# Attention schedule reordered in pairs of groups, and the LayerNorm and RMS reciprocal square roots moved to other engines and functions

A Trainium2 kernel in raw Bass, reviewed for correctness before it was run.

## The reference

~~~python
import numpy as np
import jax
import jax.numpy as jnp
def _softmax(x, axis=-1):
    return jax.nn.softmax(x, axis=axis)
def _gelu(x):
    return jax.nn.gelu(x, approximate=True)
def _silu(x):
    return jax.nn.silu(x)
def _sigmoid(x):
    return jax.nn.sigmoid(x)
def _layernorm(x, axis=-1, eps=1e-05):
    m = jnp.mean(x, axis=axis, keepdims=True)
    v = jnp.var(x, axis=axis, keepdims=True)
    return (x - m) / jnp.sqrt(v + eps)
def _scatter_add(tgt, idx, src, axis=0):
    return tgt.at[idx].add(src)
def _segment_sum(src, seg, n):
    return jax.ops.segment_sum(src, seg, n)
kernel_name = 'mk_vit_tower_d1_tok_img1024_r4_b8f14a'
def setup_inputs(seed: int=0):
    np.random.seed(seed)
    _w = jnp.asarray
    def _rec_inputs():
        import jax
        import jax.numpy as jnp
        _rk = jax.random.key(seed)
        x = -0.000222058 + 0.999998 * jax.random.normal(jax.random.fold_in(_rk, 1), (64, 3, 64, 64), jnp.float32)
        return x
    x = _rec_inputs()
    def _L0_tok_setup():
        import jax, jax.numpy as jnp
        import numpy as np
        IMG, PS, C, OUT = (64, 16, 3, 256)
        NP = IMG // PS
        IN_FEAT = C * PS * PS
        key = jax.random.key(seed)
        k1, k2, k3, k4 = jax.random.split(key, 4)
        x = jax.random.normal(k1, (128, C, IMG, IMG), dtype=jnp.float32)
        W = jax.random.normal(k2, (OUT, IN_FEAT), dtype=jnp.float32) / np.sqrt(IN_FEAT)
        b = jax.random.normal(k3, (OUT,), dtype=jnp.float32) * 0.01
        pos_emb = jax.random.normal(k4, (NP * NP, OUT), dtype=jnp.float32)
        return {'x': x, 'W': W, 'b': b, 'pos_emb': pos_emb}
    _L0_tok_all = _L0_tok_setup()
    _L0_tok_in = {k: v for k, v in _L0_tok_all.items() if k in ('W', 'b', 'pos_emb')}
    del _L0_tok_all
    def _L0_attn_setup():
        import jax, jax.numpy as jnp
        import numpy as np
        B, T, D = (2, 512, 256)
        H = 16
        HD = D // H
        DL = 128
        NR = 64
        EPS = 1.1920929e-07
        def _rms_norm(x, w):
            ms = jnp.mean(jnp.square(x), axis=-1, keepdims=True)
            return x * jax.lax.rsqrt(ms + EPS) * w
        key = jax.random.key(seed)
        ks = jax.random.split(key, 10)
        s = 0.02
        return {'x': jax.random.normal(ks[0], (B, T, D), dtype=jnp.float32), 'W_DQ': jax.random.normal(ks[1], (DL, HD), dtype=jnp.float32) * s, 'W_UQ': jax.random.normal(ks[2], (HD, DL), dtype=jnp.float32) * s, 'W_DKV': jax.random.normal(ks[3], (2 * DL, HD), dtype=jnp.float32) * s, 'W_UKV': jax.random.normal(ks[4], (2 * HD, 2 * DL), dtype=jnp.float32) * s, 'W_QR': jax.random.normal(ks[5], (NR, HD), dtype=jnp.float32) * s, 'W_KR': jax.random.normal(ks[6], (NR, HD), dtype=jnp.float32) * s, 'W_O': jax.random.normal(ks[7], (HD, HD), dtype=jnp.float32) * s, 'q_norm_w': jnp.ones((HD,), dtype=jnp.float32), 'k_norm_w': jnp.ones((HD,), dtype=jnp.float32)}
    _L0_attn_all = _L0_attn_setup()
    _L0_attn_in = {k: v for k, v in _L0_attn_all.items() if k in ('W_DQ', 'W_UQ', 'W_DKV', 'W_UKV', 'W_QR', 'W_KR', 'W_O', 'q_norm_w', 'k_norm_w')}
    del _L0_attn_all
    def _L0_ffn_setup():
        import jax, jax.numpy as jnp
        import numpy as np
        B, S, D, F, E = (4, 512, 256, 1024, 4)
        key = jax.random.key(seed)
        ks = jax.random.split(key, 8)
        sd = 1.0 / np.sqrt(D)
        sf = 1.0 / np.sqrt(F)
        return {'x': jax.random.normal(ks[0], (B, S, D), dtype=jnp.float32), 'W1': jax.random.uniform(ks[1], (E, D, F), jnp.float32, -sd, sd), 'b1': jax.random.uniform(ks[2], (E, F), jnp.float32, -sd, sd), 'W2': jax.random.uniform(ks[3], (E, F, D), jnp.float32, -sf, sf), 'b2': jax.random.uniform(ks[4], (E, D), jnp.float32, -sf, sf), 'Wu': jax.random.uniform(ks[5], (D, 1), jnp.float32, -sd, sd), 'bu': jax.random.uniform(ks[6], (1,), jnp.float32, -sd, sd)}
    _L0_ffn_all = _L0_ffn_setup()
    _L0_ffn_in = {k: v for k, v in _L0_ffn_all.items() if k in ('W1', 'b1', 'W2', 'b2', 'Wu', 'bu')}
    del _L0_ffn_all
    return {'x': x, 'L0_tok_W': _L0_tok_in['W'], 'L0_tok_b': _L0_tok_in['b'], 'L0_tok_pos_emb': _L0_tok_in['pos_emb'], 'L0_attn_W_DQ': _L0_attn_in['W_DQ'], 'L0_attn_W_UQ': _L0_attn_in['W_UQ'], 'L0_attn_W_DKV': _L0_attn_in['W_DKV'], 'L0_attn_W_UKV': _L0_attn_in['W_UKV'], 'L0_attn_W_QR': _L0_attn_in['W_QR'], 'L0_attn_W_KR': _L0_attn_in['W_KR'], 'L0_attn_W_O': _L0_attn_in['W_O'], 'L0_attn_q_norm_w': _L0_attn_in['q_norm_w'], 'L0_attn_k_norm_w': _L0_attn_in['k_norm_w'], 'L0_ffn_W1': _L0_ffn_in['W1'], 'L0_ffn_b1': _L0_ffn_in['b1'], 'L0_ffn_W2': _L0_ffn_in['W2'], 'L0_ffn_b2': _L0_ffn_in['b2'], 'L0_ffn_Wu': _L0_ffn_in['Wu'], 'L0_ffn_bu': _L0_ffn_in['bu']}
def reference(x, L0_tok_W, L0_tok_b, L0_tok_pos_emb, L0_attn_W_DQ, L0_attn_W_UQ, L0_attn_W_DKV, L0_attn_W_UKV, L0_attn_W_QR, L0_attn_W_KR, L0_attn_W_O, L0_attn_q_norm_w, L0_attn_k_norm_w, L0_ffn_W1, L0_ffn_b1, L0_ffn_W2, L0_ffn_b2, L0_ffn_Wu, L0_ffn_bu):
    import jax
    import jax.numpy as jnp
    def _L0_tok_ref(x, W, b, pos_emb):
        import jax, jax.numpy as jnp
        import numpy as np
        IMG, PS, C, OUT = (64, 16, 3, 256)
        NP = IMG // PS
        IN_FEAT = C * PS * PS
        B = x.shape[0]
        p = x.reshape(B, C, NP, PS, NP, PS).transpose(0, 1, 2, 4, 3, 5)
        p = p.transpose(0, 2, 3, 1, 4, 5)
        p = p.reshape(B, NP * NP, IN_FEAT)
        out = jnp.einsum('bnf,of->bno', p, W) + b + pos_emb
        return out
    def _L0_attn_ref(x, W_DQ, W_UQ, W_DKV, W_UKV, W_QR, W_KR, W_O, q_norm_w, k_norm_w):
        import jax, jax.numpy as jnp
        import numpy as np
        B, T, D = (2, 512, 256)
        H = 16
        HD = D // H
        DL = 128
        NR = 64
        EPS = 1.1920929e-07
        def _rms_norm(x, w):
            ms = jnp.mean(jnp.square(x), axis=-1, keepdims=True)
            return x * jax.lax.rsqrt(ms + EPS) * w
        b, t, d = x.shape
        scale = HD ** (-0.5)
        xh = x.reshape(b, t, H, HD).transpose(0, 2, 1, 3)
        c_q = jnp.einsum('bhtd,ld->bhtl', xh, W_DQ)
        q_c = jnp.einsum('bhtl,dl->bhtd', c_q, W_UQ)
        q_c_norm = _rms_norm(q_c, q_norm_w)
        q_r = jnp.einsum('bhtd,rd->bhtr', q_c_norm, W_QR)
        q = jnp.concatenate([q_c_norm, q_r], axis=-1)
        c_kv = jnp.einsum('bhtd,ld->bhtl', xh, W_DKV)
        kv = jnp.einsum('bhtl,dl->bhtd', c_kv, W_UKV)
        k_c, v_c = (kv[..., :HD], kv[..., HD:])
        k_c_norm = _rms_norm(k_c, k_norm_w)
        k_r = jnp.einsum('bhtd,rd->bhtr', xh, W_KR)
        k = jnp.concatenate([k_c_norm, k_r], axis=-1)
        scores = jnp.einsum('bhqd,bhkd->bhqk', q, k) * scale
        causal = jnp.triu(jnp.full((t, t), -jnp.inf, dtype=scores.dtype), k=1)
        attn = jax.nn.softmax(scores + causal, axis=-1)
        ctx = jnp.einsum('bhqk,bhkd->bhqd', attn, v_c)
        out = jnp.einsum('bhtd,od->bhto', ctx, W_O)
        return out.transpose(0, 2, 1, 3).reshape(b, t, d)
    def _L0_ffn_ref(x, W1, b1, W2, b2, Wu, bu):
        import jax, jax.numpy as jnp
        import numpy as np
        B, S, D, F, E = (4, 512, 256, 1024, 4)
        n_exp = W1.shape[0]
        seq = x.shape[1]
        u = jax.nn.sigmoid(jnp.einsum('bsd,do->bso', x, Wu) + bu)[..., 0]
        k = jnp.clip(jnp.ceil(u * n_exp), 1, n_exp).astype(jnp.int32)
        h = jax.nn.relu(jnp.einsum('bsd,edf->bsef', x, W1) + b1)
        y = jnp.einsum('bsef,efd->bsed', h, W2) + b2
        s_idx = jnp.arange(seq)
        out = jnp.zeros_like(x)
        for i in range(1, n_exp + 1):
            e_idx = (s_idx + i - 1) % n_exp
            y_i = jnp.take_along_axis(y, e_idx[None, :, None, None], axis=2)[:, :, 0, :]
            w = jnp.where(k >= i, u / i, 0.0)
            out = out + w[..., None] * y_i
        return out
    h = _L0_tok_ref(x, L0_tok_W, L0_tok_b, L0_tok_pos_emb)
    h = h + _L0_attn_ref(_layernorm(h, axis=-1), L0_attn_W_DQ, L0_attn_W_UQ, L0_attn_W_DKV, L0_attn_W_UKV, L0_attn_W_QR, L0_attn_W_KR, L0_attn_W_O, L0_attn_q_norm_w, L0_attn_k_norm_w)
    h = h + _L0_ffn_ref(_layernorm(h, axis=-1), L0_ffn_W1, L0_ffn_b1, L0_ffn_W2, L0_ffn_b2, L0_ffn_Wu, L0_ffn_bu)
    return h
_drawn_inputs = setup_inputs
def setup_inputs(seed=0):
    import zlib
    import numpy as np
    out = dict(_drawn_inputs(seed))
    spreads = {'L0_attn_q_norm_w': (1.0, 0.6), 'L0_attn_k_norm_w': (1.0, 0.6)}
    factors = {'L0_tok_b': 7.655,
     'L0_attn_W_DQ': 8.0,
     'L0_attn_W_UQ': 8.0,
     'L0_attn_W_DKV': 8.0,
     'L0_attn_W_UKV': 8.0,
     'L0_attn_W_QR': 8.0,
     'L0_attn_W_KR': 8.0,
     'L0_attn_W_O': 8.0,
     'L0_ffn_b1': 8.0,
     'L0_ffn_b2': 7.837}
    for name, (base, spread) in spreads.items():
        noise = np.random.default_rng([zlib.crc32(name.encode()), seed]).standard_normal(out[name].shape)
        drawn = base * np.exp(spread * noise) if base else spread * noise
        out[name] = jnp.asarray(drawn.astype(out[name].dtype))
    for name, factor in factors.items():
        out[name] = (out[name] * factor).astype(out[name].dtype)
    return out
~~~

## The kernel before

This version passed the check below.

~~~python
from contextlib import ExitStack
import numpy as np
import concourse.bass as bass
from concourse import mybir
F32 = mybir.dt.float32
F32R = mybir.dt.float32r
BF16 = mybir.dt.bfloat16
FP16 = mybir.dt.float16
ALU = mybir.AluOpType
ACT = mybir.ActivationFunctionType
AXX = mybir.AxisListType.X
P = 128
D = 256
NC_ = D // P
H, HD = 16, 16
HC = P // HD
T = 16
IMGS = 64
TOK = IMGS * T
GROUPS = TOK // P
GI = P // T
HALF_GROUPS = GROUPS // 2
HT = TOK // 2
KF = 768 // P
E = 4
FF = 1024
FC = FF // P
CLS = 4
LN_EPS = 1e-5
RMS_EPS = 1.1920929e-07
SCALE = HD ** -0.5
MASKED = -1e30
LN3 = float(np.log(3.0))
PARTS = [(0, 0), (0, 1), (0, 2), (1, 0), (1, 1)]
THRESH = [None, -LN3, 0.0, LN3]
XR = 2
UNITS = [(0, 0), (1, 0), (0, 1), (1, 1), (2, 0), (2, 1), (3, 0), (3, 1)]
STAGES = 8
def attention_order():
    first, second = [], []
    for slot in range(STAGES + HALF_GROUPS - 1):
        first += [(slot - g, g) for g in range(HALF_GROUPS) if 0 <= slot - g < STAGES]
    start = {4: 0, 5: 2, 6: 6, 7: 8}
    for slot in range(2 * STAGES):
        second.append([(slot - at, g) for g, at in start.items() if 0 <= slot - at < STAGES])
    return first, second
FIRST, SECOND = attention_order()
ORDER = [("att", s, g) for s, g in FIRST]
_ffn = [(kind, n, fc) for n in range(len(UNITS)) for kind in ("layer1", "layer2") for fc in range(FC)]
for _slot, _items in enumerate(SECOND):
    _f = _ffn[2 * _slot:2 * _slot + 2]
    _a = [("att", s, g) for s, g in _items]
    ORDER += _a[:1] + _f[:1] + _a[1:2] + _f[1:] + _a[2:]
ORDER += _ffn[2 * len(SECOND):]
SPLIT = {8 + i: (i // 4, i % 4) for i in range(16)}
for _m, _n, _fc in ((4, 2, 0), (5, 3, 0), (6, 3, 4), (7, 4, 0)):
    for _q in range(4):
        SPLIT[ORDER.index(("layer2", _n, _fc + _q))] = (_m, _q)
SETUP = {}
_at = 0
for _n, _w in (("wdq", 128), ("wuq", 128), ("wdkv", 256), ("wuk", 256), ("wkr", 128), ("wqr", 128),
               ("wuv", 256), ("wo", 128), ("wk", 256), ("bias", 256)):
    SETUP[_n] = (_at, _at + _w)
    _at += _w
SETUP_W = _at
KEEP = {}
_at = 0
for _n, _w in (("pos", 256), ("wq", 256), ("wu", 256), ("b1", 32), ("bu", 1), ("ident", 128),
               ("block", HC), ("causal", T), ("eps", 2)):
    KEEP[_n] = (_at, _at + _w)
    _at += _w
KEEP_W = _at
def build(nc, x, wtok, setup, keep, w1, w2, b2, out, h2s, ws):
    with ExitStack() as ctx:
        def sb(name, shape, dt=F32):
            return ctx.enter_context(nc.sbuf_tensor(name, shape, dt))
        def sem(name):
            return ctx.enter_context(nc.semaphore(name))
        keep_sb = sb("keep_sb", [P, KEEP_W])
        raw = sb("raw", [P, 2048])
        xt = sb("xt", [P, XR, KF, P])
        wtok_sb = sb("wtok_sb", [P, KF, D])
        wbd = sb("wbd", [P, 4, P])
        b2_sb = sb("b2_sb", [P, E, D])
        w1h = [sb(f"w1h{i}", [P, NC_, FF], F32R) for i in range(2)]
        w1l = [sb(f"w1l{i}", [P, NC_, FF], F32R) for i in range(2)]
        w2h = [sb(f"w2h{i}", [P, FC, D], F32R) for i in range(2)]
        w2l = [sb(f"w2l{i}", [P, FC, D], F32R) for i in range(2)]
        hid_h = sb("hid_h", [P, FC, HT], F32R)
        hid_l = sb("hid_l", [P, FC, HT], F32R)
        hid = sb("hid", [P, 2, HT])
        x2t_h = sb("x2t_h", [P, NC_, 2, HT], F32R)
        x2t_l = sb("x2t_l", [P, NC_, 2, HT], F32R)
        acc = sb("acc", [P, 2 * CLS, D])
        wcls = sb("wcls", [P, 2 * CLS, 4])
        hres = sb("hres", [P, 4, D])
        nk = sb("nk", [P, 4, 2, D])
        normed, kbuf = nk[:, :, 0, :], nk[:, :, 1, :]
        tbuf = sb("tbuf", [P, 4, 2, P])
        u_sb = tbuf[:, 3, :, :]
        wqk = keep_sb[:, KEEP["wq"][0]:KEEP["wq"][1]]
        sp16 = sb("sp16", [P, 4, 2, 2, P], FP16)
        kt3 = sb("kt3", [P, 4, 3, 2, P], BF16)
        v3 = sb("v3", [P, 4, 3, H, HD + 1], BF16)
        bd = sb("bd", [P, 2, 4, HC, P], FP16)
        bnst = sb("bnst", [P, 4, 6])
        mv = sb("mv", [P, 2 * GROUPS, 2])
        rstd = sb("rstd", [P, 2 * GROUPS])
        ssq = sb("ssq", [P, 4, 2 * H])
        rinv = sb("rinv", [P, 4, 2 * H])
        mx = sb("mx", [P, 4, 2 * GI])
        rsum = sb("rsum", [P, 4, H])
        zr = sb("zr", [P, GROUPS])
        zt = sb("zt", [P, GROUPS])
        ez = sb("ez", [P, GROUPS])
        uu = sb("uu", [P, GROUPS])
        wmix = sb("wmix", [P, GROUPS, 4])
        def kp(name):
            a, b = KEEP[name]
            return keep_sb[:, a:b]
        def st(name, rows=P):
            a, b = SETUP[name]
            return raw[0:rows, a:b]
        psum = ctx.enter_context(nc.psum_tensor("psum", [P, 8, 512], F32))
        bank = [psum[:, i, :] for i in range(8)]
        def pair(g):
            return (4, 6, 0, 2)[g] if g < HALF_GROUPS else 2 * (g % 2)
        def early(g):
            return bank[g] if g < HALF_GROUPS else bank[pair(g) + 1]
        def after(g):
            return bank[pair(g)]
        def proj_banks(g):
            return psum[:, pair(g):pair(g) + 2, :]
        ld_keep, ld_setup, ld_wtok, ld_b2 = sem("ld_keep"), sem("ld_setup"), sem("ld_wtok"), sem("ld_b2")
        ld_x = [sem(f"ld_x{i}") for i in range(XR)]
        ld_raw = [sem(f"ld_raw{i}") for i in range(4)]
        ld_acc = [sem(f"ld_acc{i}") for i in range(2)]
        st_h2 = [sem(f"st_h2{i}") for i in range(4)]
        st_w = sem("st_w")
        st_out = sem("st_out")
        setup_pe, setup_u, setup_done, ones_ready = sem("setup_pe"), sem("setup_u"), sem("setup_done"), sem("ones_ready")
        patch_done, hnt_done, proj_done, qkt_done = sem("patch_done"), sem("hnt_done"), sem("proj_done"), sem("qkt_done")
        score_done, pt_done, ctx_done, x2t_done = sem("score_done"), sem("pt_done"), sem("ctx_done"), sem("x2t_done")
        stats_ready, std_ready, hn_ready, hnt_ready = sem("stats_ready"), sem("std_ready"), sem("hn_ready"), sem("hnt_ready")
        sq_ready, va_ready, vrest_ready, v_ready = sem("sq_ready"), sem("va_ready"), sem("vrest_ready"), sem("v_ready")
        ssq_ready, rms_ready, qk_ready = sem("ssq_ready"), sem("rms_ready"), sem("qk_ready")
        qka_ready, krest_ready, k_ready = sem("qka_ready"), sem("krest_ready"), sem("k_ready")
        qbd_ready, pbd_ready = sem("qbd_ready"), sem("pbd_ready")
        s_ready, p_ready, pta_ready = sem("s_ready"), sem("p_ready"), sem("pta_ready")
        stats2_ready, std2_ready, x2_ready = sem("stats2_ready"), sem("std2_ready"), sem("x2_ready")
        x2th_ready, x2tl_ready = sem("x2th_ready"), sem("x2tl_ready")
        z_ready, ez_ready, wmix_ready = sem("z_ready"), sem("ez_ready"), sem("wmix_ready")
        wh_ready, wl_ready = sem("wh_ready"), sem("wl_ready")
        l1_done, hid_ready, hidl_ready = sem("l1_done"), sem("hid_ready"), sem("hidl_ready")
        l2_done, acc_ready = sem("l2_done"), sem("acc_ready")
        bias_ready = sem("bias_ready")
        dve_chain, pool_chain, act_chain = sem("dve_chain"), sem("pool_chain"), sem("act_chain")
        def wslots(m):
            s = (m // 2) % 2
            hi, lo = ((w2h, w2l) if m % 2 else (w1h, w1l))
            return (hi[s][:, :, :].rearrange("p a b -> p (a b)"), lo[s][:, :, :].rearrange("p a b -> p (a b)"))
        def wait_slot_free(eng, m):
            e = m // 2
            if e >= 2:
                n = UNITS.index((e - 2, 1))
                if m % 2 == 0:
                    eng.wait_ge(l1_done, FC * (n + 1))
                else:
                    eng.wait_ge(l2_done, 2 * (n + 1))
        bd_uses = [(s, g) for _, s, g in [i for i in ORDER if i[0] == "att"] if s in (3, 5)]
        def bd_slot(s, g):
            return bd_uses.index((s, g)) % 2
        def wait_bd_free(eng, s, g):
            k = bd_uses.index((s, g)) - 2
            if k >= 0:
                s0, g0 = bd_uses[k]
                eng.wait_ge(score_done if s0 == 3 else ctx_done, g0 + 1)
        block = ctx.enter_context(nc.Block())
        @block.sync
        def _(sp):
            def load_x(g):
                if g >= XR:
                    sp.wait_ge(patch_done, g - XR + 1)
                sp.dma_start(xt[:, g % XR, :, :], x[g]).then_inc(ld_x[g % XR], 16)
            def load_raw(m):
                e = m // 2
                for q in range(4):
                    if m == 0:
                        if q == 0:
                            sp.wait_ge(setup_done, 1)
                    else:
                        sp.wait_ge(wl_ready, 4 * (m - 1) + q + 1)
                    dst = raw[:, q * 512:(q + 1) * 512]
                    if m % 2 == 0:
                        c, f = q // 2, (q % 2) * 512
                        sp.dma_start(dst, w1[e][c * P:(c + 1) * P, f:f + 512]).then_inc(ld_raw[q], 16)
                    else:
                        sp.dma_start(dst.rearrange("p (c f) -> p c f", c=2),
                                     w2[e][2 * q * P:2 * (q + 1) * P, :].rearrange("(c p) f -> p c f", p=P)
                                     ).then_inc(ld_raw[q], 16)
            def load_acc(hf):
                for gg in range(4):
                    sp.wait_ge(st_h2[gg], 16 * (hf + 1))
                sp.wait_ge(st_w, 16 * (hf + 1))
                rows = h2s[hf * HT:(hf + 1) * HT, :].rearrange("(b j i) d -> j b i d", j=CLS, i=4)
                wrows = ws[hf * HT:(hf + 1) * HT, :].rearrange("(b j i) d -> j b i d", j=CLS, i=4)
                for j in range(CLS):
                    sp.dma_start(acc[:, hf * CLS + j, :], rows[j]).then_inc(ld_acc[hf], 16)
                    sp.dma_start(wcls[:, hf * CLS + j, :], wrows[j]).then_inc(ld_acc[hf], 16)
            sp.dma_start(keep_sb[:, :], keep).then_inc(ld_keep, 16)
            sp.dma_start(raw[:, 0:SETUP_W], setup).then_inc(ld_setup, 16)
            load_x(0)
            sp.dma_start(wtok_sb[:, :, :], wtok).then_inc(ld_wtok, 16)
            load_x(1)
            load_x(2)
            load_raw(0)
            load_x(3)
            load_raw(1)
            sp.dma_start(b2_sb[:, :, :].rearrange("p e d -> p (e d)"), b2).then_inc(ld_b2, 16)
            load_x(4)
            load_raw(2)
            load_x(5)
            load_raw(3)
            load_x(6)
            load_acc(0)
            load_x(7)
            load_acc(1)
            for m in range(4, 2 * E):
                load_raw(m)
            orow = out.rearrange("b (i j) d -> j b i d", j=CLS)
            for hf in range(2):
                n = UNITS.index((E - 1, hf))
                for j in range(CLS):
                    sp.wait_ge(acc_ready, 2 * n + j // 2 + 1)
                    sp.dma_start(orow[j, hf * 32:(hf + 1) * 32], acc[:, hf * CLS + j, :]).then_inc(st_out, 16)
            sp.wait_ge(st_out, 16 * 2 * CLS)
        @block.tensor
        def _(pe):
            ident = kp("ident")
            def mm(o, a, b, first, last, group=True):
                return pe.matmul(o, a, b, start=first, stop=last, skip_group_check=not group)
            def setup_products():
                pe.wait_ge(ld_keep, 16)
                pe.wait_ge(ld_setup, 16)
                for c in range(2):
                    r = mm(bank[5][:, c * P:(c + 1) * P], st("wuv", HD)[:, c * P:(c + 1) * P], st("wo", HD), True, True)
                r.then_inc(setup_pe, 1)
                mm(bank[4][:, 0:P], st("wdq"), st("wuq"), True, True)
                for c in range(2):
                    mm(bank[4][:, P:2 * P], st("wdkv")[:, c * P:(c + 1) * P], st("wuk")[:, c * P:(c + 1) * P], c == 0, c == 1)
                mm(bank[4][:, 2 * P:3 * P], st("wkr", 64), st("wqr", 64), True, True)
                pe.wait_ge(setup_u, 1)
                for c in range(2):
                    r = mm(bank[4][:, 3 * P:4 * P], st("wdkv")[:, c * P:(c + 1) * P], u_sb[:, c, :], c == 0, c == 1)
                r.then_inc(setup_pe, 1)
            def step(s, g):
                gg = g % 4
                if s == 0:
                    pe.wait_ge(ld_x[g % XR], 16 * (g // XR + 1))
                    if g == 0:
                        pe.wait_ge(ld_wtok, 16)
                    if g >= 4:
                        pe.wait_ge(qk_ready, g - 1)
                        pe.wait_ge(vrest_ready, g - 1)
                    for c in range(KF):
                        r = mm(early(g)[:, 0:D], xt[:, g % XR, c, :], wtok_sb[:, c, :], c == 0, c == KF - 1)
                    r.then_inc(patch_done, 1)
                elif s == 1:
                    pe.wait_ge(hn_ready, g + 1)
                    for c in range(NC_):
                        r = pe.transpose(early(g)[:, c * P:(c + 1) * P], normed[:, gg, c * P:(c + 1) * P], ident)
                    r.then_inc(hnt_done, 1)
                elif s == 2:
                    if g == 0:
                        pe.wait_ge(setup_done, 1)
                    pe.wait_ge(hnt_ready, g + 1)
                    if g >= 4:
                        pe.wait_ge(x2tl_ready, g - 1)
                    for c in range(NC_):
                        r = mm(proj_banks(g)[:, c, :], tbuf[:, gg, c, :],
                               wbd[:, :, :].rearrange("p a b -> p (a b)"), True, True)
                    r.then_inc(proj_done, 1)
                elif s == 3:
                    pe.wait_ge(qk_ready, g + 1)
                    pe.wait_ge(vrest_ready, g + 1)
                    for c in range(NC_):
                        pe.transpose(after(g)[:, c * P:(c + 1) * P], normed[:, gg, c * P:(c + 1) * P], ident)
                    for c in range(NC_):
                        r = pe.transpose(after(g)[:, (2 + c) * P:(3 + c) * P], kbuf[:, gg, c * P:(c + 1) * P], ident)
                    r.then_inc(qkt_done, 1)
                elif s == 4:
                    pe.wait_ge(qbd_ready, g + 1)
                    pe.wait_ge(k_ready, g + 1)
                    for c in range(NC_):
                        for b in range(GI):
                            o = (c * GI + b) * T
                            for n, (a, m) in enumerate(PARTS):
                                r = mm(after(g)[:, o:o + T], bd[:, bd_slot(3, g), 2 * a + c, b, :],
                                       kt3[:, gg, m, c, b * T:(b + 1) * T], n == 0, n == len(PARTS) - 1)
                    r.then_inc(score_done, 1)
                elif s == 5:
                    pe.wait_ge(p_ready, g + 1)
                    for c in range(NC_):
                        r = pe.transpose(after(g)[:, c * P:(c + 1) * P], kbuf[:, gg, c * P:(c + 1) * P], ident)
                    r.then_inc(pt_done, 1)
                elif s == 6:
                    pe.wait_ge(pbd_ready, g + 1)
                    pe.wait_ge(v_ready, g + 1)
                    for h in range(H):
                        c, hc = h // HC, h % HC
                        for n, (a, m) in enumerate(PARTS):
                            r = mm(after(g)[:, h * (HD + 1):(h + 1) * (HD + 1)], bd[:, bd_slot(5, g), 2 * a + c, hc, :],
                                   v3[:, gg, m, h, :], n == 0, n == len(PARTS) - 1)
                    r.then_inc(ctx_done, 1)
                else:
                    pe.wait_ge(x2_ready, g + 1)
                    for c in range(NC_):
                        r = pe.transpose(after(g)[:, c * P:(c + 1) * P], normed[:, gg, c * P:(c + 1) * P], ident)
                    r.then_inc(x2t_done, 1)
            def layer1(n, fc):
                e, hf = UNITS[n]
                k = n * FC + fc
                if fc == 0:
                    pe.wait_ge(wl_ready, 4 * (2 * e + 1))
                    pe.wait_ge(x2tl_ready, 4 * (hf + 1))
                if k >= 2:
                    pe.wait_ge(hid_ready, k - 1)
                f = slice(fc * P, (fc + 1) * P)
                ps = bank[4 + k % 2]
                for c in range(NC_):
                    mm(ps[:, :], w1h[e % 2][:, c, f], x2t_h[:, c, hf, :], c == 0, False)
                    mm(ps[:, :], w1h[e % 2][:, c, f], x2t_l[:, c, hf, :], False, False)
                    r = mm(ps[:, :], w1l[e % 2][:, c, f], x2t_h[:, c, hf, :], False, c == NC_ - 1)
                r.then_inc(l1_done, 1)
            def layer2(n, fc):
                e, hf = UNITS[n]
                if fc == 0:
                    pe.wait_ge(wl_ready, 4 * (2 * e + 2))
                    if n:
                        pe.wait_ge(acc_ready, 2 * n)
                pe.wait_ge(hidl_ready, n * FC + fc + 1)
                for j in range(CLS):
                    t = slice(j * P, (j + 1) * P)
                    o = bank[6 + j // 2][:, (j % 2) * D:(j % 2 + 1) * D]
                    mm(o, hid_h[:, fc, t], w2h[e % 2][:, fc, :], fc == 0 and j % 2 == 0, False, False)
                    mm(o, hid_h[:, fc, t], w2l[e % 2][:, fc, :], False, False, False)
                    r = mm(o, hid_l[:, fc, t], w2h[e % 2][:, fc, :], False, fc == FC - 1, False)
                    if fc == FC - 1 and j % 2:
                        r.then_inc(l2_done, 1)
            setup_products()
            for kind, a, b in ORDER:
                {"att": step, "layer1": layer1, "layer2": layer2}[kind](a, b)
        @block.scalar
        def _(act):
            chained = [0]
            def two(ap):
                return ap.rearrange("p (a b) -> p a b", a=2)
            def rsqrt(o, a, eps, ready):
                chained[0] += 1
                act.activation(o, a, ACT.Ln, bias=kp("eps")[:, eps:eps + 1]).then_inc(act_chain, 1)
                act.wait_ge(act_chain, chained[0])
                act.activation(o, o, ACT.Exp, scale=-0.5).then_inc(ready, 1)
            def step(s, g):
                gg = g % 4
                if s == 0:
                    if g == 0:
                        act.wait_ge(ld_keep, 16)
                    act.wait_ge(stats_ready, g + 1)
                    rsqrt(rstd[:, g:g + 1], mv[:, g, 1:2], 0, std_ready)
                elif s == 1:
                    act.wait_ge(hnt_done, g + 1)
                    act.activation(tbuf[:, gg, :, :], two(early(g)[:, 0:D]), ACT.Copy).then_inc(hnt_ready, 1)
                elif s == 2:
                    act.wait_ge(proj_done, g + 1)
                    ps = proj_banks(g)
                    act.activation(nk[:, gg, :, :].rearrange("p a (c f) -> p c a f", c=NC_),
                                   ps[:, :, 0:2 * P].rearrange("p c (a f) -> p c a f", a=2),
                                   ACT.Square).then_inc(sq_ready, 1)
                    if g == 0:
                        act.wait_ge(ones_ready, 1)
                    act.activation(v3[:, gg, 0, :, 0:HD].rearrange("p (c h) d -> p c h d", c=NC_),
                                   ps[:, :, 3 * P:4 * P].rearrange("p c (h d) -> p c h d", h=HC),
                                   ACT.Copy).then_inc(va_ready, 1)
                    act.wait_ge(ssq_ready, g + 1)
                    rsqrt(rinv[:, gg, :], ssq[:, gg, :], 1, rms_ready)
                elif s == 3:
                    act.wait_ge(qkt_done, g + 1)
                    act.activation(sp16[:, gg, 0, :, :], two(after(g)[:, 0:D]), ACT.Copy)
                    act.activation(kt3[:, gg, 0, :, :], two(after(g)[:, D:2 * D]), ACT.Copy).then_inc(qka_ready, 1)
                elif s == 4:
                    act.wait_ge(s_ready, g + 1)
                    act.activation(kbuf[:, gg, :], kbuf[:, gg, :], ACT.Exp).then_inc(p_ready, 1)
                elif s == 5:
                    act.wait_ge(pt_done, g + 1)
                    act.activation(sp16[:, gg, 0, :, :], two(after(g)[:, 0:D]), ACT.Copy).then_inc(pta_ready, 1)
                elif s == 6:
                    act.wait_ge(stats2_ready, g + 1)
                    rsqrt(rstd[:, GROUPS + g:GROUPS + g + 1], mv[:, GROUPS + g, 1:2], 0, std2_ready)
                    act.dma_start(h2s[g * P:(g + 1) * P, :], hres[:, gg, :]).then_inc(st_h2[gg], 16)
                elif s == 7:
                    act.wait_ge(x2t_done, g + 1)
                    for c in range(NC_):
                        r = act.activation(
                            x2t_h[:, c, g // 4, :].rearrange("p (j g b i) -> p g b j i", j=CLS, g=4, i=4)[:, gg],
                            after(g)[:, c * P:(c + 1) * P].rearrange("p (b j i) -> p b j i", j=CLS, i=4), ACT.Copy)
                    r.then_inc(x2th_ready, 1)
            def routing(hf):
                gs = slice(4 * hf, 4 * hf + 4)
                act.wait_ge(z_ready, hf + 1)
                act.activation(ez[:, gs], zt[:, gs], ACT.Exp, scale=-1.0).then_inc(ez_ready, 1)
                act.wait_ge(wmix_ready, hf + 1)
                act.dma_start(ws[hf * HT:(hf + 1) * HT, :].rearrange("(g p) i -> p g i", p=P),
                              wmix[:, gs, :]).then_inc(st_w, 16)
            def split_hi(m, quarter):
                act.wait_ge(ld_raw[quarter], 16 * (m + 1))
                wait_slot_free(act, m)
                f = slice(quarter * 512, (quarter + 1) * 512)
                act.activation(wslots(m)[0][:, f], raw[:, f], ACT.Copy).then_inc(wh_ready, 1)
            def hidden(n, fc):
                e, _ = UNITS[n]
                k = n * FC + fc
                act.wait_ge(l1_done, k + 1)
                if k >= 2:
                    act.wait_ge(hidl_ready, k - 1)
                b1 = kp("b1")[:, e * FC + fc:e * FC + fc + 1]
                act.activation(hid_h[:, fc, :], bank[4 + k % 2][:, :], ACT.Relu, bias=b1)
                act.activation(hid[:, k % 2, :], bank[4 + k % 2][:, :], ACT.Relu, bias=b1).then_inc(hid_ready, 1)
            for at, (kind, a, b) in enumerate(ORDER):
                if kind == "att":
                    step(a, b)
                elif kind == "layer1":
                    hidden(a, b)
                if at in SPLIT:
                    split_hi(*SPLIT[at])
                if kind == "att" and a == STAGES - 1 and b % 4 == 3:
                    routing(b // 4)
        @block.gpsimd
        def _(pool):
            chained = [0]
            def link(ins):
                chained[0] += 1
                ins.then_inc(pool_chain, 1)
                pool.wait_ge(pool_chain, chained[0])
            def step(s, g):
                gg = g % 4
                if s == 2:
                    pool.wait_ge(vrest_ready, g + 1)
                    rest = tbuf[:, gg, :, :].rearrange("p c (h d) -> p (c h) d", d=HD)
                    link(pool.tensor_copy(v3[:, gg, 1, :, 0:HD], rest))
                    pool.tensor_tensor(v3[:, gg, 2, :, 0:HD], rest, v3[:, gg, 1, :, 0:HD], ALU.subtract).then_inc(v_ready, 1)
                elif s == 3:
                    pool.wait_ge(krest_ready, g + 1)
                    rest = kbuf[:, gg, :].rearrange("p (c t) -> p c t", c=NC_)
                    link(pool.tensor_copy(kt3[:, gg, 1, :, :], rest))
                    pool.tensor_tensor(kt3[:, gg, 2, :, :], rest, kt3[:, gg, 1, :, :], ALU.subtract).then_inc(k_ready, 1)
            def split_lo(m, quarter):
                pool.wait_ge(wh_ready, 4 * m + quarter + 1)
                hi, lo = wslots(m)
                f = slice(quarter * 512, (quarter + 1) * 512)
                pool.tensor_tensor(lo[:, f], raw[:, f], hi[:, f].bitcast(F32), ALU.subtract).then_inc(wl_ready, 1)
            link(pool.memset(v3[:, :, :, :, :].rearrange("p a b h d -> p (a b h d)"), 0.0))
            pool.memset(v3[:, :, 0, :, HD:HD + 1], 1.0).then_inc(ones_ready, 1)
            for at, (kind, a, b) in enumerate(ORDER):
                if kind == "att":
                    step(a, b)
                if at in SPLIT:
                    split_lo(*SPLIT[at])
        @block.vector
        def _(dve):
            chained = [0]
            def link(ins):
                chained[0] += 1
                ins.then_inc(dve_chain, 1)
                dve.wait_ge(dve_chain, chained[0])
            def setup_weights():
                dve.wait_ge(setup_pe, 1)
                dve.tensor_copy(u_sb, bank[5][:, 0:2 * P].rearrange("p (a b) -> p a b", a=2)).then_inc(setup_u, 1)
                dve.wait_ge(ld_keep, 16)
                link(dve.tensor_tensor(kp("pos"), kp("pos"), st("bias"), ALU.add))
                dve.wait_ge(setup_pe, 2)
                link(dve.tensor_tensor(wbd[:, :, :].rearrange("p n (h d) -> p n h d", h=HC),
                                       bank[4][:, :].rearrange("p (n h d) -> p n h d", n=4, h=HC),
                                       kp("block").unsqueeze(1).unsqueeze(3).to_broadcast([P, 4, HC, HD]), ALU.mult))
                link(dve.scalar_tensor_tensor(wbd[:, 2, :], wbd[:, 2, :], HD ** 0.5 * SCALE, kp("wq")[:, 0:P],
                                              ALU.mult, ALU.mult))
                dve.scalar_tensor_tensor(wqk, kp("wq"), HD * SCALE, st("wk"), ALU.mult, ALU.mult).then_inc(setup_done, 1)
            def stats(gg, at):
                link(dve.bn_stats(bnst[:, gg, :], hres[:, gg, :]))
                return dve.bn_aggr(mv[:, at, :], bnst[:, gg, :])
            def normalise(g, at, std, ready):
                gg = g % 4
                dve.wait_ge(std, g + 1)
                dve.tensor_scalar(normed[:, gg, :], hres[:, gg, :], mv[:, at, 0:1], rstd[:, at:at + 1],
                                  ALU.subtract, ALU.mult).then_inc(ready, 1)
            def spread_queries(g):
                a = sp16[:, g % 4, :, :, :].rearrange("p s c (b q) -> p (s c) b q", q=T)
                for h in range(HC):
                    r = dve.tensor_scalar(bd[:, bd_slot(3, g), :, :, h * T:(h + 1) * T], a, kp("block")[:, h:h + 1], None, ALU.mult)
                r.then_inc(qbd_ready, 1)
            def spread_probabilities(g):
                a = sp16[:, g % 4, :, :, :].rearrange("p s c (h q) -> p (s c) h q", q=T)
                for b in range(GI):
                    r = dve.tensor_scalar(bd[:, bd_slot(5, g), :, :, b * T:(b + 1) * T], a, kp("block")[:, b:b + 1], None, ALU.mult)
                r.then_inc(pbd_ready, 1)
            def heads(ap):
                return ap.rearrange("p (h d) -> p h d", d=HD)
            def chunked_heads(ap):
                return ap.rearrange("p c (h d) -> p c h d", d=HD)
            def norm_qk(g):
                gg = g % 4
                ps = proj_banks(g)
                dve.wait_ge(rms_ready, g + 1)
                rb = rinv[:, gg, :].rearrange("p (a c h) -> p c a h", c=NC_, a=2).unsqueeze(4).to_broadcast(
                    [P, NC_, 2, HC, HD])
                qn = normed[:, gg, :].rearrange("p (c h d) -> p c h d", c=NC_, d=HD)
                kn = kbuf[:, gg, :].rearrange("p (c h d) -> p c h d", c=NC_, d=HD)
                kn2 = kbuf[:, gg, :].rearrange("p (c f) -> p c f", c=NC_)
                link(dve.tensor_tensor(kn, chunked_heads(ps[:, :, P:2 * P]), rb[:, :, 1], ALU.mult))
                dve.tensor_tensor(qn, chunked_heads(ps[:, :, 0:P]), rb[:, :, 0], ALU.mult)
                link(dve.tensor_tensor(kbuf[:, gg, :], kbuf[:, gg, :], wqk, ALU.mult))
                dve.tensor_tensor(kn2, kn2, ps[:, :, 2 * P:3 * P], ALU.add).then_inc(qk_ready, 1)
            def step(s, g):
                gg = g % 4
                if s == 0:
                    dve.wait_ge(patch_done, g + 1)
                    if g >= 4:
                        dve.wait_ge(st_h2[gg], 16)
                    link(dve.tensor_tensor(hres[:, gg, :], early(g)[:, 0:D], kp("pos"), ALU.add))
                    stats(gg, g).then_inc(stats_ready, 1)
                elif s == 2:
                    dve.wait_ge(sq_ready, g + 1)
                    dve.tensor_reduce(ssq[:, gg, :], nk[:, gg, :, :].rearrange("p a (h d) -> p (a h) d", d=HD),
                                      AXX, ALU.add).then_inc(ssq_ready, 1)
                    dve.wait_ge(va_ready, g + 1)
                    dve.tensor_tensor(chunked_heads(tbuf[:, gg, :, :]), chunked_heads(proj_banks(g)[:, :, 3 * P:4 * P]),
                                      v3[:, gg, 0, :, 0:HD].rearrange("p (c h) d -> p c h d", c=NC_),
                                      ALU.subtract).then_inc(vrest_ready, 1)
                elif s == 3:
                    dve.wait_ge(qka_ready, g + 1)
                    b2v = after(g)[:, :].rearrange("p (n c t) -> p n c t", n=2, c=NC_)
                    dve.tensor_tensor(kbuf[:, gg, :].rearrange("p (c t) -> p c t", c=NC_), b2v[:, 1], kt3[:, gg, 0, :, :],
                                      ALU.subtract).then_inc(krest_ready, 1)
                    link(dve.tensor_tensor(sp16[:, gg, 1, :, :], b2v[:, 0], sp16[:, gg, 0, :, :], ALU.subtract))
                    wait_bd_free(dve, s, g)
                    spread_queries(g)
                elif s == 4:
                    dve.wait_ge(score_done, g + 1)
                    sc = kbuf[:, gg, :].rearrange("p (a k) -> p a k", k=T)
                    link(dve.tensor_tensor(sc, after(g)[:, 0:D].rearrange("p (a k) -> p a k", k=T),
                                           kp("causal").unsqueeze(1).to_broadcast([P, 2 * GI, T]), ALU.add))
                    link(dve.tensor_reduce(mx[:, gg, :], sc, AXX, ALU.max))
                    dve.tensor_tensor(sc, sc, mx[:, gg, :].unsqueeze(2).to_broadcast([P, 2 * GI, T]),
                                      ALU.subtract).then_inc(s_ready, 1)
                elif s == 5:
                    dve.wait_ge(pta_ready, g + 1)
                    link(dve.tensor_tensor(sp16[:, gg, 1, :, :], after(g)[:, 0:D].rearrange("p (c t) -> p c t", c=NC_),
                                           sp16[:, gg, 0, :, :], ALU.subtract))
                    wait_bd_free(dve, s, g)
                    spread_probabilities(g)
                elif s == 6:
                    dve.wait_ge(ctx_done, g + 1)
                    cx = after(g)[:, 0:H * (HD + 1)].rearrange("p (h d) -> p h d", d=HD + 1)
                    link(dve.reciprocal(rsum[:, gg, :], cx[:, :, HD]))
                    link(dve.tensor_tensor(heads(kbuf[:, gg, :]), cx[:, :, 0:HD],
                                           rsum[:, gg, :].unsqueeze(2).to_broadcast([P, H, HD]), ALU.mult))
                    link(dve.tensor_tensor(hres[:, gg, :], hres[:, gg, :], kbuf[:, gg, :], ALU.add))
                    at = GROUPS + g
                    r = stats(gg, at)
                    r.then_inc(stats2_ready, 1)
                    dve.wait_ge(stats2_ready, g + 1)
                    dve.scalar_tensor_tensor(kbuf[:, gg, :], hres[:, gg, :], mv[:, at, 0:1], kp("wu"),
                                             ALU.subtract, ALU.mult, accum_out=zr[:, g:g + 1])
                elif s == 7:
                    dve.wait_ge(x2th_ready, g + 1)
                    for c in range(NC_):
                        def cols(t):
                            return t[:, c, g // 4, :].rearrange("p (j g b i) -> p g b j i", j=CLS, g=4, i=4)[:, gg]
                        r = dve.tensor_tensor(cols(x2t_l), after(g)[:, c * P:(c + 1) * P].rearrange(
                            "p (b j i) -> p b j i", j=CLS, i=4), cols(x2t_h).bitcast(F32), ALU.subtract)
                    r.then_inc(x2tl_ready, 1)
            def finish(s, g):
                if s == 0:
                    normalise(g, g, std_ready, hn_ready)
                elif s == 2:
                    norm_qk(g)
                elif s == 6:
                    normalise(g, GROUPS + g, std2_ready, x2_ready)
            def routing(hf):
                gs = slice(4 * hf, 4 * hf + 4)
                dve.wait_ge(x2_ready, 4 * (hf + 1))
                link(dve.tensor_tensor(zt[:, gs], zr[:, gs], rstd[:, GROUPS + 4 * hf:GROUPS + 4 * hf + 4], ALU.mult))
                dve.tensor_scalar(zt[:, gs], zt[:, gs], kp("bu"), None, ALU.add).then_inc(z_ready, 1)
                dve.wait_ge(ez_ready, hf + 1)
                link(dve.tensor_scalar(uu[:, gs], ez[:, gs], 1.0, None, ALU.add))
                link(dve.reciprocal(uu[:, gs], uu[:, gs]))
                for i in range(1, 4):
                    r = dve.tensor_scalar(wmix[:, gs, i], zt[:, gs], THRESH[i], 1.0 / (i + 1), ALU.is_gt, ALU.mult)
                link(r)
                for i in range(1, 4):
                    dve.tensor_tensor(wmix[:, gs, i], wmix[:, gs, i], uu[:, gs], ALU.mult)
                dve.tensor_copy(wmix[:, gs, 0], uu[:, gs]).then_inc(wmix_ready, 1)
            def hidden_lo(n, fc):
                k = n * FC + fc
                dve.wait_ge(hid_ready, k + 1)
                dve.tensor_tensor(hid_l[:, fc, :], hid[:, k % 2, :], hid_h[:, fc, :].bitcast(F32),
                                  ALU.subtract).then_inc(hidl_ready, 1)
            def weight(n, j):
                e, hf = UNITS[n]
                i = (e - j) % 4
                return wcls[:, hf * CLS + j, i:i + 1]
            def mix_bias(n):
                e, hf = UNITS[n]
                if e == 0:
                    dve.wait_ge(ld_acc[hf], 16 * 2 * CLS)
                    if hf == 0:
                        dve.wait_ge(ld_b2, 16)
                if n:
                    dve.wait_ge(acc_ready, 2 * n)
                for j in range(CLS):
                    a = acc[:, hf * CLS + j, :]
                    r = dve.scalar_tensor_tensor(a, b2_sb[:, e, :], weight(n, j), a, ALU.mult, ALU.add)
                r.then_inc(bias_ready, 1)
            def mix(n):
                _, hf = UNITS[n]
                dve.wait_ge(bias_ready, n + 1)
                for j in range(CLS):
                    if j % 2 == 0:
                        dve.wait_ge(l2_done, 2 * n + j // 2 + 1)
                    a = acc[:, hf * CLS + j, :]
                    r = dve.scalar_tensor_tensor(a, bank[6 + j // 2][:, (j % 2) * D:(j % 2 + 1) * D], weight(n, j), a,
                                                 ALU.mult, ALU.add)
                    if j % 2:
                        r.then_inc(acc_ready, 1)
            setup_weights()
            held = None
            for kind, a, b in ORDER:
                if held and kind == "att" and held[1] == b:
                    finish(*held)
                    held = None
                if kind == "att":
                    step(a, b)
                elif kind == "layer1":
                    if b == 0 and a:
                        mix(a - 1)
                    hidden_lo(a, b)
                elif b == FC - 2:
                    mix_bias(a)
                if held:
                    finish(*held)
                    held = None
                if kind == "att":
                    if a in (0, 2, 6):
                        held = (a, b)
                    if a == STAGES - 1 and b % 4 == 3:
                        routing(b // 4)
            mix(len(UNITS) - 1)
def kernel(**inputs):
    import concourse.bacc as bacc
    from concourse.bass_utils import run_bass_kernel_spmd
    a = {k: np.ascontiguousarray(v) for k, v in inputs.items()}
    x = a["x"].reshape(GROUPS, GI, 3, 4, 16, 4, 16)
    x = x.transpose(0, 2, 4, 6, 1, 5, 3).reshape(GROUPS, KF, P, P)
    x = np.ascontiguousarray(x.transpose(0, 2, 1, 3))
    wtok = np.ascontiguousarray(a["L0_tok_W"].reshape(D, KF, P).transpose(2, 1, 0))
    at = {k[len("L0_attn_"):]: v for k, v in a.items() if k.startswith("L0_attn_")}
    def chunks(w):
        return w.reshape(2, P, -1).transpose(1, 0, 2).reshape(P, -1)
    def rows(v):
        return np.broadcast_to(v.reshape(1, -1), (P, v.size))
    f32 = np.float32
    setup = np.zeros((P, SETUP_W), f32)
    keep = np.zeros((P, KEEP_W), f32)
    def put(t, where, name, v):
        s = where[name][0]
        t[:v.shape[0], s:s + v.shape[1]] = v
    put(setup, SETUP, "wdq", np.tile(at["W_DQ"], (1, HC)))
    put(setup, SETUP, "wuq", np.tile(at["W_UQ"].T, (1, HC)))
    put(setup, SETUP, "wdkv", chunks(np.tile(at["W_DKV"], (1, HC))))
    put(setup, SETUP, "wuk", chunks(np.tile(at["W_UKV"][:HD].T, (1, HC))))
    put(setup, SETUP, "wkr", np.tile(at["W_KR"], (1, HC)))
    put(setup, SETUP, "wqr", np.tile(at["W_QR"], (1, HC)))
    put(setup, SETUP, "wuv", at["W_UKV"][HD:])
    put(setup, SETUP, "wo", np.tile(at["W_O"].T, (1, HC)))
    put(setup, SETUP, "wk", rows(np.tile(at["k_norm_w"], H)))
    put(setup, SETUP, "bias", rows(a["L0_tok_b"]))
    put(keep, KEEP, "eps", np.broadcast_to(np.array([LN_EPS, HD * RMS_EPS], f32), (P, 2)))
    pos = a["L0_tok_pos_emb"].reshape(4, 4, D).transpose(1, 0, 2).reshape(T, D)
    put(keep, KEEP, "pos", np.tile(pos, (GI, 1)))
    put(keep, KEEP, "wq", rows(np.tile(at["q_norm_w"], H)))
    put(keep, KEEP, "wu", rows(a["L0_ffn_Wu"]))
    put(keep, KEEP, "b1", a["L0_ffn_b1"].reshape(E * FC, P).T)
    put(keep, KEEP, "bu", rows(a["L0_ffn_bu"]))
    part = np.arange(P)
    put(keep, KEEP, "ident", np.eye(P, dtype=f32))
    put(keep, KEEP, "block", (part[:, None] // T == np.arange(HC)[None]).astype(f32))
    order = np.arange(T)
    s_of = 4 * (order % 4) + order // 4
    put(keep, KEEP, "causal", np.where(s_of[None] <= s_of[part % T][:, None], 0.0, MASKED).astype(f32))
    b2 = rows(a["L0_ffn_b2"].reshape(-1))
    nc = bacc.Bacc("TRN2", target_bir_lowering=False, num_devices=1)
    arrays = {"x_t": x, "wtok_t": wtok, "setup": setup, "keep": keep, "w1": a["L0_ffn_W1"], "w2": a["L0_ffn_W2"],
              "b2_rows": np.ascontiguousarray(b2)}
    aps = [nc.dram_tensor(n, v.shape, mybir.dt.from_np(v.dtype), kind="ExternalInput").ap() for n, v in arrays.items()]
    out = nc.dram_tensor("out", (IMGS, T, D), F32, kind="ExternalOutput").ap()
    h2s = nc.dram_tensor("h2_rows", (TOK, D), F32, kind="Internal").ap()
    ws = nc.dram_tensor("mix_rows", (TOK, 4), F32, kind="Internal").ap()
    build(nc, *aps, out, h2s, ws)
    r = run_bass_kernel_spmd(nc, [arrays], core_ids=[0])
    return r.results[0]["out"]
~~~

## The change

The change runs the first four attention groups two abreast, and reorders the last four so the group further along no longer always goes first in its slot. It also takes the LayerNorm reciprocal square root off the scalar engine: the vector engine adds epsilon to the variance and GpSimd raises it to the power -0.5 from a constant column. The RMS norm becomes one `Sqrt` activation followed by a vector reciprocal. This replaces each chained `Ln`/`Exp` pair and shortens the scalar queue.

~~~diff
--- before.py
+++ after.py
@@ -37,11 +37,12 @@
 UNITS = [(0, 0), (1, 0), (0, 1), (1, 1), (2, 0), (2, 1), (3, 0), (3, 1)]
 STAGES = 8
 def attention_order():
     first, second = [], []
-    for slot in range(STAGES + HALF_GROUPS - 1):
-        first += [(slot - g, g) for g in range(HALF_GROUPS) if 0 <= slot - g < STAGES]
-    start = {4: 0, 5: 2, 6: 6, 7: 8}
+    start = {0: 0, 1: 0, 2: 1, 3: 1}
+    for slot in range(STAGES + 1):
+        first += [(slot - at, g) for g, at in start.items() if 0 <= slot - at < STAGES]
+    start = {5: 2, 4: 0, 7: 8, 6: 6}
     for slot in range(2 * STAGES):
         second.append([(slot - at, g) for g, at in start.items() if 0 <= slot - at < STAGES])
     return first, second
 FIRST, SECOND = attention_order()
@@ -65,9 +66,9 @@
 SETUP_W = _at
 KEEP = {}
 _at = 0
 for _n, _w in (("pos", 256), ("wq", 256), ("wu", 256), ("b1", 32), ("bu", 1), ("ident", 128),
-               ("block", HC), ("causal", T), ("eps", 2)):
+               ("block", HC), ("causal", T), ("eps", 1), ("power", 1)):
     KEEP[_n] = (_at, _at + _w)
     _at += _w
 KEEP_W = _at
 def build(nc, x, wtok, setup, keep, w1, w2, b2, out, h2s, ws):
@@ -153,9 +154,9 @@
         wh_ready, wl_ready = sem("wh_ready"), sem("wl_ready")
         l1_done, hid_ready, hidl_ready = sem("l1_done"), sem("hid_ready"), sem("hidl_ready")
         l2_done, acc_ready = sem("l2_done"), sem("acc_ready")
         bias_ready = sem("bias_ready")
-        dve_chain, pool_chain, act_chain = sem("dve_chain"), sem("pool_chain"), sem("act_chain")
+        dve_chain, pool_chain = sem("dve_chain"), sem("pool_chain")
         def wslots(m):
             s = (m // 2) % 2
             hi, lo = ((w2h, w2l) if m % 2 else (w1h, w1l))
             return (hi[s][:, :, :].rearrange("p a b -> p (a b)"), lo[s][:, :, :].rearrange("p a b -> p (a b)"))
@@ -351,24 +352,13 @@
             for kind, a, b in ORDER:
                 {"att": step, "layer1": layer1, "layer2": layer2}[kind](a, b)
         @block.scalar
         def _(act):
-            chained = [0]
             def two(ap):
                 return ap.rearrange("p (a b) -> p a b", a=2)
-            def rsqrt(o, a, eps, ready):
-                chained[0] += 1
-                act.activation(o, a, ACT.Ln, bias=kp("eps")[:, eps:eps + 1]).then_inc(act_chain, 1)
-                act.wait_ge(act_chain, chained[0])
-                act.activation(o, o, ACT.Exp, scale=-0.5).then_inc(ready, 1)
             def step(s, g):
                 gg = g % 4
-                if s == 0:
-                    if g == 0:
-                        act.wait_ge(ld_keep, 16)
-                    act.wait_ge(stats_ready, g + 1)
-                    rsqrt(rstd[:, g:g + 1], mv[:, g, 1:2], 0, std_ready)
-                elif s == 1:
+                if s == 1:
                     act.wait_ge(hnt_done, g + 1)
                     act.activation(tbuf[:, gg, :, :], two(early(g)[:, 0:D]), ACT.Copy).then_inc(hnt_ready, 1)
                 elif s == 2:
                     act.wait_ge(proj_done, g + 1)
@@ -381,9 +371,11 @@
                     act.activation(v3[:, gg, 0, :, 0:HD].rearrange("p (c h) d -> p c h d", c=NC_),
                                    ps[:, :, 3 * P:4 * P].rearrange("p c (h d) -> p c h d", h=HC),
                                    ACT.Copy).then_inc(va_ready, 1)
                     act.wait_ge(ssq_ready, g + 1)
-                    rsqrt(rinv[:, gg, :], ssq[:, gg, :], 1, rms_ready)
+                    if g == 0:
+                        act.wait_ge(ld_keep, 16)
+                    act.activation(rinv[:, gg, :], ssq[:, gg, :], ACT.Sqrt, bias=kp("eps")).then_inc(rms_ready, 1)
                 elif s == 3:
                     act.wait_ge(qkt_done, g + 1)
                     act.activation(sp16[:, gg, 0, :, :], two(after(g)[:, 0:D]), ACT.Copy)
                     act.activation(kt3[:, gg, 0, :, :], two(after(g)[:, D:2 * D]), ACT.Copy).then_inc(qka_ready, 1)
@@ -394,9 +386,8 @@
                     act.wait_ge(pt_done, g + 1)
                     act.activation(sp16[:, gg, 0, :, :], two(after(g)[:, 0:D]), ACT.Copy).then_inc(pta_ready, 1)
                 elif s == 6:
                     act.wait_ge(stats2_ready, g + 1)
-                    rsqrt(rstd[:, GROUPS + g:GROUPS + g + 1], mv[:, GROUPS + g, 1:2], 0, std2_ready)
                     act.dma_start(h2s[g * P:(g + 1) * P, :], hres[:, gg, :]).then_inc(st_h2[gg], 16)
                 elif s == 7:
                     act.wait_ge(x2t_done, g + 1)
                     for c in range(NC_):
@@ -442,9 +433,17 @@
                 ins.then_inc(pool_chain, 1)
                 pool.wait_ge(pool_chain, chained[0])
             def step(s, g):
                 gg = g % 4
-                if s == 2:
+                if s == 0:
+                    if g == 0:
+                        pool.wait_ge(ld_keep, 16)
+                    pool.wait_ge(stats_ready, g + 1)
+                    rsqrt(g, std_ready)
+                elif s == 6:
+                    pool.wait_ge(stats2_ready, g + 1)
+                    rsqrt(GROUPS + g, std2_ready)
+                elif s == 2:
                     pool.wait_ge(vrest_ready, g + 1)
                     rest = tbuf[:, gg, :, :].rearrange("p c (h d) -> p (c h) d", d=HD)
                     link(pool.tensor_copy(v3[:, gg, 1, :, 0:HD], rest))
                     pool.tensor_tensor(v3[:, gg, 2, :, 0:HD], rest, v3[:, gg, 1, :, 0:HD], ALU.subtract).then_inc(v_ready, 1)
@@ -452,8 +451,11 @@
                     pool.wait_ge(krest_ready, g + 1)
                     rest = kbuf[:, gg, :].rearrange("p (c t) -> p c t", c=NC_)
                     link(pool.tensor_copy(kt3[:, gg, 1, :, :], rest))
                     pool.tensor_tensor(kt3[:, gg, 2, :, :], rest, kt3[:, gg, 1, :, :], ALU.subtract).then_inc(k_ready, 1)
+            def rsqrt(at, ready):
+                r = rstd[:, at:at + 1]
+                pool.tensor_tensor(r, r, kp("power"), ALU.pow).then_inc(ready, 1)
             def split_lo(m, quarter):
                 pool.wait_ge(wh_ready, 4 * m + quarter + 1)
                 hi, lo = wslots(m)
                 f = slice(quarter * 512, (quarter + 1) * 512)
@@ -485,9 +487,10 @@
                                               ALU.mult, ALU.mult))
                 dve.scalar_tensor_tensor(wqk, kp("wq"), HD * SCALE, st("wk"), ALU.mult, ALU.mult).then_inc(setup_done, 1)
             def stats(gg, at):
                 link(dve.bn_stats(bnst[:, gg, :], hres[:, gg, :]))
-                return dve.bn_aggr(mv[:, at, :], bnst[:, gg, :])
+                link(dve.bn_aggr(mv[:, at, :], bnst[:, gg, :]))
+                return dve.tensor_scalar(rstd[:, at:at + 1], mv[:, at, 1:2], LN_EPS, None, ALU.add)
             def normalise(g, at, std, ready):
                 gg = g % 4
                 dve.wait_ge(std, g + 1)
                 dve.tensor_scalar(normed[:, gg, :], hres[:, gg, :], mv[:, at, 0:1], rstd[:, at:at + 1],
@@ -509,8 +512,9 @@
             def norm_qk(g):
                 gg = g % 4
                 ps = proj_banks(g)
                 dve.wait_ge(rms_ready, g + 1)
+                link(dve.reciprocal(rinv[:, gg, :], rinv[:, gg, :]))
                 rb = rinv[:, gg, :].rearrange("p (a c h) -> p c a h", c=NC_, a=2).unsqueeze(4).to_broadcast(
                     [P, NC_, 2, HC, HD])
                 qn = normed[:, gg, :].rearrange("p (c h d) -> p c h d", c=NC_, d=HD)
                 kn = kbuf[:, gg, :].rearrange("p (c h d) -> p c h d", c=NC_, d=HD)
@@ -682,9 +686,10 @@
     put(setup, SETUP, "wuv", at["W_UKV"][HD:])
     put(setup, SETUP, "wo", np.tile(at["W_O"].T, (1, HC)))
     put(setup, SETUP, "wk", rows(np.tile(at["k_norm_w"], H)))
     put(setup, SETUP, "bias", rows(a["L0_tok_b"]))
-    put(keep, KEEP, "eps", np.broadcast_to(np.array([LN_EPS, HD * RMS_EPS], f32), (P, 2)))
+    keep[:, KEEP["eps"][0]] = HD * RMS_EPS
+    keep[:, KEEP["power"][0]] = -0.5
     pos = a["L0_tok_pos_emb"].reshape(4, 4, D).transpose(1, 0, 2).reshape(T, D)
     put(keep, KEEP, "pos", np.tile(pos, (GI, 1)))
     put(keep, KEEP, "wq", rows(np.tile(at["q_norm_w"], H)))
     put(keep, KEEP, "wu", rows(a["L0_ffn_Wu"]))
~~~

## The check

The check is the build for the chip, then a run in the instruction-level simulator with its race detector on. The run must end, and the outputs must be finite and agree with the reference within bounds. The ways it can end:

A. it passes
B. a data race: two accesses to the same memory (SBUF, PSUM or DRAM) that nothing orders, a PSUM bank conflict among them
C. a semaphore race: a wait that different increments can meet, or an increment or clear that is not ordered with a wait and can change what the wait sees
D. deadlock or hang: instructions wait on each other for ever, whether the build finds the cycle, the simulator stops, or the run times out
E. NaN or inf turns up in an output or on the way
F. wrong values: finite, but they differ from the reference by more than the check allows
G. a read of memory that was never written or still holds another tile's data, or an access out of bounds
H. the build refuses the kernel: no space, an operand or instruction that the hardware rules do not allow, or a check of the builder such as low-precision accumulation
I. the chip stops the program with an error

## The review, before the run

**Counted semaphores under the new order.** Nearly every wait is of the form `g + 1`, so each stage must visit groups in ascending order. `FIRST` now starts (0,0),(0,1),(1,0),(1,1),(0,2),(0,3),(2,0),(2,1). Every stage still sees 0,1,2,3, and there are still 32 items. In `SECOND` the starts 0, 2, 6, 8 are distinct and rise with g. The dict order 5,4,7,6 only permutes items inside a slot, so every stage sees 4,5,6,7.

**The `bd` ring.** `bd_uses` is rebuilt from `ORDER`: (3,0..3), (5,0..3), (3,4), (3,5), (5,4), (5,5), (3,6), (3,7), (5,6), (5,7).
- The tight case is (5,0) at index 18. It reuses the slot of (3,2) and waits `score_done >= 3`, while PE issues (4,2) only at index 20.
- PE's (5,0) and (5,1) need `p_ready` 1 and 2, which come from DVE indices 14 and 15. (4,2) needs `qbd_ready` and `k_ready` 3, which come from DVE index 16 and Pool after it. PE therefore reaches (4,2) without DVE passing 18.
- (5,1) waits `score_done >= 4` from (4,3) at index 21, and the same argument holds.
- (5,4) waits `score_done >= 5`, met by (4,4) in slot 4. (5,5) waits 6, met in slot 6. (3,6) and (3,7) wait `ctx_done` 5 and 6. All are issued earlier.

**Deferred `finish`.** It lags one item. At (2,0) the vector step runs before `normalise` of group 3; PE's (2,0) needs only `setup_done` and `hnt_ready >= 1`. At slot 9, (7,5) runs before `norm_qk(6)`, and `x2_ready >= 6` is already given. No cycle found.

**New Pool waits.** Pool now blocks in stages 0 and 6 on `stats_ready` and `stats2_ready`. DVE posts both in `step`, before the `finish` that waits on `std_ready` or `std2_ready`. `split_lo` at indices 8–23 needs `wh_ready` from ACT at the same indices. SP's `load_raw(1..3)` need `wl_ready` from Pool four indices earlier. `load_x(4)` and `load_x(5)` need `patch_done` 3 and 4, issued at indices 4 and 5.

**PSUM.** Group 2 projects into banks 0 and 1, and group 3 into 2 and 3. Their waits `hnt_ready >= 3` and `>= 4` cover the early readers of those banks. (0,7) now precedes (2,6); it writes bank 3 after `qk_ready >= 6`, while group 5 is in bank 2. The feed-forward layers keep banks 4–7, entered after `x2tl_ready >= 4`.

**`rstd` and `rinv`.**
- `bn_aggr` is now linked before the add that reads `mv`. The add carries the increment, Pool waits on it, and DVE waits on Pool. Columns are distinct for each group and norm.
- Pool waits `ld_keep` before reading `kp("power")`. ACT's wait moved to its first use of `kp("eps")`.
- ACT no longer reads `mv`. Its `hres` store still waits `stats2_ready`.
- The in-place reciprocal on `rinv` is linked before both reads. ACT rewrites that slot only after `ssq_ready` of group g+4, which DVE posts after `norm_qk(g)`.

**Group-slot reuse.** `hres` waits `st_h2[gg]`. `normed`, `kbuf` and `tbuf` for g+4 follow stage 7 of g. The removed ACT wait on `stats_ready` is covered by the chain through `hn_ready` and `hnt_done`.

**Numerics.** (var + 1e-5)^-0.5 and 1/sqrt(ssq + 16·eps) equal the old formulas, and both arguments are positive. The Trainium skill's page "ScalarE: Activation LUTs" flags `Rsqrt` and `Reciprocal` as inaccurate and recommends a `Sqrt` activation; it measures sqrt at no more than 58 ULP against 165 for exp. Routing thresholds are discontinuous, but the new error is no larger.

**Least trusted place.** `pool.tensor_tensor(r, r, kp("power"), ALU.pow)` is a GpSimd op not used before in this kernel. Its operands are legal: SBUF, fp32, [128, 1]. Whether the builder accepts `pow` there cannot be read from the code. Supplying the exponent as a tensor column suggests a deliberately chosen legal form.

A 85%, B 3%, C 1%, D 4%, E 1%, F 2%, G 0.5%, H 3%, I 0.5%.

Forecast: A

## The result

The version passed the check.

## Why

The run shows that the build accepted the program, that the race detector found nothing, that the run ended, and that values stayed within bounds. The version before the change passed the same check, so two things are at risk: the new visiting order and the moved square roots.

**Counts under the new order.** Waits such as `pe.wait_ge(hn_ready, g + 1)` name a count, not a group, so every stage must visit groups in rising order.
- In the first half, `start = {0: 0, 1: 0, 2: 1, 3: 1}` gives each stage groups 0, 1, 2, 3.
- In the second, `start = {5: 2, 4: 0, 7: 8, 6: 6}` lists 5 before 4, but their starts differ, so the dict order only permutes different stages inside one slot.
- Equal starts for 4 and 5 with that dict order would have put group 5 first in every stage. The `g + 1` counts would then have stood for the wrong group (not run).

**The two-slot `bd` ring.** `bd_uses` is derived from `ORDER`, so it follows the new schedule.
- The tight spot is (5,0), item 18. DVE waits there for `score_done` 3, which PE posts at (4,2), item 20.
- PE's items 18 and 19 need `p_ready` 1 and 2, which follow from DVE items 14 and 15.
- PE's item 20 needs `qbd_ready` 3 and `k_ready` 3, which follow from DVE item 16. Nothing PE needs before posting lies behind DVE's wait.

**Pool's new place in the chain.** Pool waits on `stats_ready` and `stats2_ready`. DVE posts them in `step` and waits on `std_ready` or `std2_ready` only in `finish`, which runs later. Had DVE waited for `std_ready` before posting the matching `stats_ready`, the two would have waited on each other (not run).

**The `rstd` and `rinv` handoffs.**
- `link(dve.bn_aggr(mv[:, at, :], bnst[:, gg, :]))` orders the aggregate before the add that reads `mv`. The callers attach the increment to that add, Pool raises the column in place, and DVE reads it after Pool's increment. Leaving the increment on `bn_aggr` would have let Pool meet the add unordered (not run).
- `link(dve.reciprocal(rinv[:, gg, :], rinv[:, gg, :]))` orders the in-place inverse before both multiplies. The Trainium skill's "VectorE: DVE Perf Modes" says that the pipeline drain does not make such a same-engine read safe. ACT rewrites the slot only after `ssq_ready` of group g+4, posted after `norm_qk(g)`.

**PSUM.** Groups 0 and 1 project into banks 4–5 and 6–7, groups 2 and 3 into 0–1 and 2–3. PE's `hnt_ready` waits of 3 and 4 cover the early readers of banks 0–3. In the second half, the `qk_ready`, `vrest_ready` and `x2tl_ready` waits at `g >= 4` guard banks 0–3. The feed-forward layers stay in banks 4–7.

**Values.** Both new formulas equal the old ones in exact arithmetic, and their arguments are non-negative plus epsilon. `ACT.Sqrt` leaves a root that the reciprocal inverts.

**Not settled.** The result does not show how close the values came to the bounds. No run isolates `pow`, the Sqrt path or either schedule half. The `ld_keep` waits that were added on Pool and moved on ACT may not be what carries the order: PE and DVE already wait on `ld_keep` upstream of them, and no run shows the program without them.

## On a chip

The pass leaves open how accurate `ALU.pow` on GpSimd is on silicon; no skill page states it, and the kernel uses its result in the thresholded routing. For `Sqrt`, "ScalarE: Activation LUTs" measures at most 58 ULP on [1,2) but gives a generation budget of 65536, so its error over this kernel's range is also open.

## The review in hindsight

The forecast of a pass was right. The deciding step was the count of items 14 to 21 around the `bd` ring, which showed that PE reaches (4,2) without DVE having to pass item 18. With it went the check that each stage still visits groups in ascending order.

One argument was thinner than it read: "Routing thresholds are discontinuous, but the new error is no larger." The ULP figures quoted before it concern `Sqrt` and exp. The routing value is built from `zr` and the second LayerNorm's `rstd`, which now comes from `pow`, and nothing shown gives the error of `pow`. The run shows that the values stayed within bounds for these inputs in the simulator, not that the new error is no larger.

The review named `pow` on GpSimd as the least trusted place and said that its acceptance could not be read from the code. That was the right open question, and the build closed it.

## What to carry to other kernels

When a schedule is reordered under counted semaphores, list each stage's visits and check that they still come in the order that the counts assume. Then recount every small ring, and follow both engines from the tightest wait to the increment that frees it.

When a step moves to another engine, check that the increment sits on the last write before the handoff, and that an in-place update on one engine is waited for before its next reader. When a function is swapped for another, look for an error figure for each replacement separately.
